# A change to a kernel

A Trainium2 kernel in raw Bass. Each change is traced through the code before it is run; then its result is given, and at the end why.

## The inputs

From the reference program:

~~~python
kernel_name = 'mk_macaron_d1_jaxref_r8_187b8b'
~~~

The reference program's inputs, by name, type and shape:

~~~text
L0_attn_x: float32 [4, 1024, 128]
L0_attn_Wq: float32 [128, 128]
L0_attn_Wk: float32 [128, 128]
L0_attn_Wv: float32 [128, 128]
L0_attn_Wo: float32 [128, 128]
L0_ffn_wqkv: float32 [2, 128, 1536]
L0_ffn_q_scale: float32 [2, 64]
L0_ffn_k_scale: float32 [2, 64]
L0_ffn_wo: float32 [2, 512, 128]
L0_ffn_ln_g: float32 [2, 128]
L0_ffn_ln_b: float32 [2, 128]
L0_ffn_w1: float32 [2, 128, 682]
L0_ffn_b1: float32 [2, 682]
L0_ffn_w2: float32 [2, 341, 128]
L0_ffn_b2: float32 [2, 128]
~~~

## The kernel

This version passes the check below. Parts that the changes do not touch are left out, as marked.

~~~python
from contextlib import ExitStack
import numpy as np
import concourse.bass as bass
from concourse import mybir
F32 = mybir.dt.float32
BF16 = mybir.dt.bfloat16
ALU = mybir.AluOpType
ACT = mybir.ActivationFunctionType
AX = mybir.AxisListType.X
P = 128
B, S = 4, 1024
NT = S // P
TOK = B * S
FH, FD = 8, 64
INNER = FH * FD
# ... lines 16 to 21 left out
CHN = [min(P, HID - P * j) for j in range(CH)]
GH, GD = 16, 8
LN_EPS = 1e-5
BLOCKS = 8
CW = TOK // BLOCKS
# ... lines 27 to 39 left out
class Count:
    def __init__(self, sem, per, by=1, first=1):
        self.sem, self.per, self.by, self.first = sem, per, by, first
    def at(self, layer, n, c):
        return (layer * NT + n) * (self.per * self.by) + (self.first + c * self.by)
def need(eng, count, layer, n, c):
    v = count.at(layer, n, c)
    if not isinstance(v, int) or v > count.first:
        eng.wait_ge(count.sem, v)
def program(nc, x, wqkv, qkscale, wo, w1, w2, cols, rope_cos, rope_sin, bandmask, identb_d, identf_d,
            gw, g_cos, g_sin, causal, stack_ones, out):
    ctx = ExitStack()
    with ctx:
        def sb(name, shape, dt=F32):
            return ctx.enter_context(nc.sbuf_tensor(name, shape, dt))
        def sem(name):
            return ctx.enter_context(nc.semaphore(name))
# ... lines 57 to 62 left out
        ones = sb("ones", [P, P])
# ... lines 64 to 66 left out
        eps = sb("eps", [P, 1])
# ... lines 68 to 80 left out
        qkn = sb("qkn", [P, 2, 2 * INNER])
        t1 = sb("t1", [P, 2, 2 * INNER])
        t2 = sb("t2", [P, 2, 2 * INNER])
# ... lines 84 to 92 left out
        h1 = sb("h1", [P, CW])
        hc = sb("hc", [P, CW])
        hq = sb("hq", [P, CW])
        rstd = sb("rstd", [P, CW])
        hn = sb("hn", [P, CW])
        gel = sb("gel", [P, CH, CW])
        act_t = sb("act_t", [P, CH, CW])
        ps = [ctx.enter_context(nc.psum_tensor(f"ps{i}", [P, 2, 512], F32)) for i in range(2)]
        psr = ctx.enter_context(nc.psum_tensor("psr", [P, 4, 512], F32))
        ps_qk, ps_s = ps
# ... lines 103 to 109 left out
        qst = [slots(t) for t in (prT[:].rearrange("p a u k -> p (a u k)"), qkn[:].rearrange("p a d -> p (a d)"),
# ... lines 111 to 113 left out
        parts = [t.bitcast(BF16)[:, 0:6 * CW].rearrange("p (a j t) -> p a j t", a=2, j=3)
                 for t in (qT[:].rearrange("p b j q -> p (b j q)"), oT[:].rearrange("p j b q -> p (j b q)"),
                           o_all[:, 0:3 * CW], o_all[:, 3 * CW:6 * CW])]
        resid = [t.rearrange("p (a t) -> p a t", a=2) for t in (sqk[:], o_all[:, 6 * CW:8 * CW])]
        y_flat, t1_flat, t2_flat = (t[:].rearrange("p a t -> p (a t)") for t in (y_in, t1, t2))
        def pT(kt, heads, lo, hi):
            n, c = S - kt * P, heads[0]
            if kt == 6:
                buf, at = y_flat, 3 * S
            elif kt == 7:
                buf, at = t2_flat, 3 * 512
            elif kt % 2 == 0:
                buf, at = y_flat, 0
            else:
                buf, at, c = (t1_flat, t2_flat)[c // 2], 0, c % 2
            return buf[:, at + c * n:at + (c + len(heads)) * n].rearrange("p (c n) -> p c n", n=n)[:, :, lo:hi]
        acc = ps_s
# ... lines 131 to 195 left out
        n_mean = sem("n_mean")
        n_cen = sem("n_cen")
        n_sq = sem("n_sq")
        n_var = sem("n_var")
        n_log = sem("n_log")
        n_rstd = sem("n_rstd")
        n_out = sem("n_out")
# ... lines 203 to 253 left out
        def steps(eng, step, layer0):
            for lay in range(layer0, layer0 + DEPTH):
                for n in range(2):
                    step((layer0, lay, n))
                with eng.Fori(2, NT - 1) as n:
# ... lines 259 to 270 left out
        def halves(m):
            return ((slice(0, 64), bass.ds(m * P, P)), (slice(64, P), bass.ds(m * P + 1, P)))
        def chunks(t):
            return t[:].rearrange("p a (c t) -> p (a c) t", t=CW)
# ... lines 275 to 307 left out
        def order(i):
# ... lines 309 to 311 left out
            for s, stream in enumerate(streams):
                at = 0.0
                for n, (cost, names) in enumerate(stream):
                    placed.append((at / whole[s] if whole[s] else n / 100, s, n, names))
                    at += cost
# ... lines 317 to 324 left out
        def max_slot(name):
            return psr[:, 2 * (RING1.index(name) % 2):2 * (RING1.index(name) % 2) + 2, :]
        def exp_slot(name):
            slot = SLOT2[RING2.index(name)]
            return ps_qk[:, slot, :] if slot < 2 else psr[:, slot - 2, :]
# ... lines 330 to 333 left out
        def max_slot_free(eng, name):
            at = RING1.index(name)
            if at >= 2:
                kind, g, *k = RING1[at - 2]
# ... lines 338 to 341 left out
        def exp_slot_free(eng, name):
            at = RING2.index(name)
            if SLOT2[at] >= 2 and GONE2[at] is None:
                eng.wait_ge(nT_sb, GROUPS)
            if GONE2[at] is not None:
                kind, g, k = RING2[GONE2[at]]
# ... lines 348 to 351 left out
        JOBS = [("v", 0), ("o2", 0), ("qkt", 0), ("qkt", 1), ("g", 0), ("g", 1), ("pt", 0), ("pt", 1), ("g", 2),
                ("v", 1), ("o2", 1), ("qkt", 2), ("qkt", 3), ("a", 0), ("a", 1), ("pt", 2), ("pt", 3), ("a", 2),
                ("v", 2), ("o2", 2), ("qkt", 4), ("qkt", 5), ("w2", 0), ("pt", 4), ("pt", 5), ("wo", 0),
                ("v", 3), ("o2", 3), ("qkt", 6), ("qkt", 7), ("mean", 0), ("pt", 6), ("pt", 7), ("var", 0), None, None]
        BANKS = 4
        FREED = {"qkt": qkt_sb, "pt": pt_sb, "o2": o2_sb, "g": gelu_done, "a": glu_done, "w2": yo_done, "wo": y1_done,
                 "mean": hc_done, "var": lnv_done}
        SLOT_LAG = {"qkt": (2, 1), "pt": (2, 2), "o2": (1, 3)}
        STEP_LAG = {"v": 0, "g": 2, "a": 2, "w2": 2, "wo": 1, "mean": 1, "var": 1}
        def bank(kind, number):
            return psr[:, JOBS.index((kind, number)) % BANKS, :]
        def bank_free(eng, cur, kind, number):
            at = JOBS.index((kind, number))
            for places in range(BANKS, 3 * len(JOBS), BANKS):
                gone, j = divmod(len(JOBS) - 1 - at + places, len(JOBS))
# ... lines 367 to 370 left out
                if kind_j in SLOT_LAG:
# ... lines 372 to 374 left out
                    done = per * ((slot - lag) % B) + half + 1
                else:
                    tile = back(cur, gone + STEP_LAG[kind_j])
                    done = number_j + 1
                if tile is not None:
                    if kind_j == "v":
                        need(eng, v_sb[number_j], *tile, 1)
                    else:
                        need(eng, FREED[kind_j], *tile, done)
# ... lines 384 to 386 left out
        def _(sp):
# ... lines 388 to 393 left out
            with sp.Fori(0, NT // 2) as i:
                for u in range(2):
                    sp.wait_ge(xt_ps, 2 * i + u + 1)
                    sp.dma_start(prT[:, u, 0:B, :], x[:, bass.ds((2 * i + u) * P, P), :].rearrange("b p d -> p b d")).then_inc(x_in[u], 16)
# ... lines 398 to 445 left out
            def store_parts(n):
# ... lines 447 to 450 left out
                heads, at = slice(b * GH, (b + 1) * GH), slice(u * CW, (u + 1) * CW)
                sp.dma_start(scratch_q[heads, :, :, at], parts[n % 4][:, 0, :, :]).then_inc(gparts_out[n % 4], 16)
                for j in range(3):
                    sp.dma_start(scratch_k[heads, j, :, at], parts[n % 4][:, 1, j, :]).then_inc(gparts_out[n % 4], 16)
            def load_ones(d):
                sp.dma_start(kst[d][9 * GD:9 * GD + 3, :, :],
                             stack_ones.unsqueeze(1).broadcast_to([3, GROUP, S])).then_inc(tail_in[d], 16)
            def load_stacks(g):
                if g >= DEEP:
                    sp.wait_ge(p2_ps, exp_count(g - DEEP, len(EXP_JOBS) - 1))
                for c in range(GROUP):
                    head = g * GROUP + c
                    q = scratch_q[head:head + 1, :, :, :].rearrange("o d j t -> (o d j) t").unsqueeze(0)
                    sp.dma_start(qst[g % DEEP][0:9 * GD, c, :], q.broadcast_to([3, 3 * GD, S])).then_inc(st_in[g % DEEP][c], 16)
                    k = scratch_k[head:head + 1, :, :, :].rearrange("o j d t -> (o j d) t").unsqueeze(1)
                    sp.dma_start(kst[g % DEEP][0:9 * GD, c, :], k.broadcast_to([3 * GD, 3, S])).then_inc(st_in[g % DEEP][c], 16)
            def store_max(g):
                sp.wait_ge(nT_sb, g + 1)
                for c in range(GROUP):
                    sp.dma_start(qst[g % DEEP][9 * GD:9 * GD + 3, c, :], nT[3 * NT * c:3 * NT * (c + 1), g % 2, :]).then_inc(nT_in[g % 2], 16)
            for b in range(B):
                need(sp, v_lo[b], DEPTH, 0, 1)
                need(sp, v_hi[b], DEPTH, 0, 0)
            for n in range(2 * B):
                store_parts(n)
                if n in (1, 3):
                    for k in (n - 1, n):
                        sp.wait_ge(gparts_out[k], 64)
                    load_ones(n // 2)
                    load_stacks(n // 2)
            for k in range(4):
                sp.wait_ge(gparts_out[k], 128)
            load_ones(2)
            load_stacks(2)
            store_max(0)
            for i in range(GROUPS):
                if 1 <= i < GROUPS - 2:
                    load_stacks(i + 2)
                if i + 1 < GROUPS:
                    store_max(i + 1)
            load_attention(DEPTH)
            load_wo(DEPTH)
            load_mlp(DEPTH)
            steps(sp, step, DEPTH)
            with sp.Fori(0, NT // 2) as i:
                for u in range(2):
                    sp.wait_ge(o_sb, 2 * i + u + 3)
                    sp.dma_start(out[:, bass.ds((2 * i + u) * P, P), :].rearrange("b p d -> p b d"), pr[:, u, 0:B, :]).then_inc(o_out[u], 16)
            for u in range(2):
                sp.wait_ge(o_out[u], 16 * (NT // 2 + 1))
        @block.tensor
        def _(pe):
            for c in credits["tensor"]:
                pe.sem_inc(c.sem, 1)
            pe.wait_ge(const_in, 96)
            pe.wait_ge(memsets, N_MEMSET)
            with pe.Fori(0, NT // 2) as i:
                for u in range(2):
                    pe.wait_ge(x_in[u], 16 * i + 16)
                    pe.wait_ge(xt_sb, 2 * i + u + 1)
                    for b in range(B):
# ... lines 512 to 525 stand in the diff
                def project_v(s):
                    bank_free(pe, cur, "v", s)
                    pe.matmul(bank("v", s), hs[:, s, :], wqkv_s[:, 2 * INNER:], start=True, stop=True).then_inc(v_ps.sem, 1)
                def project_qk(s):
                    if s == 0:
                        if isinstance(tile0[1], int) and tile0[1] == 0:
                            pe.wait_ge(wqkv_in, 16 * (tile0[0] + 1))
                        need(pe, hs_ready, *tile0, 1)
                    need(pe, qkn_done, *tile0, s)
                    for j in range(2):
                        last = pe.matmul(ps_qk[:, j, :], hs[:, s, :], wqkv_s[:, j * INNER:(j + 1) * INNER],
                                         start=True, stop=True)
                    last.then_inc(qk_ps.sem, 1)
                def turn_qk(s):
                    tile, b = item(cur, s, 1)
                    if tile is None:
                        return
                    for j in range(2):
                        need(pe, (rot_done, rotk_done)[j], *tile, b + 1)
                        bank_free(pe, cur, "qkt", 2 * s + j)
                        for i in range(PAIRS):
                            last = pe.transpose(bank("qkt", 2 * s + j)[:, i * P:(i + 1) * P],
                                                t1[:, b % 2, j * INNER + i * P:j * INNER + (i + 1) * P], identf[:])
                        last.then_inc(qkt_ps.sem, 1)
                def scores(s):
                    tile, b = item(cur, s, 1)
                    if tile is None:
                        return
                    need(pe, exp_done, *tile, b)
                    for i in range(2):
                        if i == 1:
                            need(pe, qkt_sb, *tile, 2 * b + 2)
                        pe.matmul(ps_s[:, i, :], identb[:], mask[:, bass.ds(tile[1], 1), :].broadcast_to([P, PAIRS, P]),
                                  start=True, stop=False, skip_group_check=True)
                    for j in range(PAIRS):
                        for w in range(2):
                            for i in range(2):
                                last = pe.matmul(ps_s[w * 64:(w + 1) * 64, i, j * P:(j + 1) * P],
                                                 qT[i * 64:(i + 1) * 64, b, j, w * 64:(w + 1) * 64],
                                                 kT[i * 64:(i + 1) * 64, b, j, w * WIN:w * WIN + P],
                                                 start=False, stop=(j == PAIRS - 1), skip_group_check=True)
                    last.then_inc(s_ps.sem, 1)
                def turn_probs(s):
                    tile, b = item(cur, s, 2)
                    if tile is None:
                        return
                    for h in range(2):
                        need(pe, p_norm, *tile, 2 * b + h + 1)
                        bank_free(pe, cur, "pt", 2 * s + h)
                        for i in range(4):
                            last = pe.transpose(bank("pt", 2 * s + h)[:, i * P:(i + 1) * P], pr[:, b % 2, 4 * h + i, :],
                                                identf[:])
                        last.then_inc(pt_ps.sem, 1)
                def weigh_values(s):
                    tile, b = item(cur, s, 3)
                    if tile is None:
                        return
                    need(pe, v_lo[b], *tile, 1)
                    need(pe, v_hi[b], *tile, 1)
                    bank_free(pe, cur, "o2", s)
# ... lines 586 to 626 left out
                def mean():
                    if tile1 is None:
                        return
                    need(pe, y1_done, *tile1, 1)
                    bank_free(pe, cur, "mean", 0)
                    pe.matmul(bank("mean", 0), ones[:], y_att[:, :, bass.ds(tile1[1] * P, P)], start=True, stop=True).then_inc(mean_ps.sem, 1)
                def variance():
                    if tile1 is None:
                        return
                    need(pe, hq_done, *tile1, 1)
                    bank_free(pe, cur, "var", 0)
                    pe.matmul(bank("var", 0), ones[:], hq[:], start=True, stop=True).then_inc(var_ps.sem, 1)
                for s in range(B):
# ... lines 640 to 651 left out
                    if s == 3:
                        mean()
# ... lines 654 to 663 left out
                    if s == 3:
                        variance()
# ... lines 666 to 671 left out
            pe.wait_ge(n_out, 1 + 2 * BLOCKS)
            for n in range(2 * B):
                z = y_in[:, n // 2, 1 + n % 2 * CW:1 + (n % 2 + 1) * CW]
                upto(pe, grot, 2 * n - 1)
                for j in range(2):
                    last = pe.matmul(ps_qk[:, j, :], gw_s[:, j, :], z, start=True, stop=True)
                last.then_inc(gqk_ps, 1)
                upto(pe, grot, 2 * n)
                for j in range(2):
                    last = pe.matmul(ps_s[:, j, :], gw_s[:, 2 + j, :], z, start=True, stop=True)
                last.then_inc(gqk_ps, 1)
                upto(pe, gv_sb, n - 1)
                for i in range(4):
                    last = pe.matmul(psr[:, n % 2, i * P:(i + 1) * P], z[:, i * P:(i + 1) * P], gw_s[:, 4, :],
# ... lines 686 to 717 left out
                for n, c in enumerate(heads):
                    own = where[:, n * (hi - lo):(n + 1) * (hi - lo)]
                    last = pe.matmul(own, kst[g % DEEP][0:9 * GD + 3, c, kt * P:(kt + 1) * P],
                                     qst[g % DEEP][0:9 * GD + 3, c, kt * P + lo:kt * P + hi], start=True, stop=lo > 0)
                    if lo == 0:
                        last = pe.matmul(own[:, 0:P], identb[:], causal_s[:, 1, :], start=False, stop=True)
                last.then_inc(p2_ps, 1)
            def products(g, kt, half):
                if kt == 0 and half == 0:
                    pe.wait_ge(vh_done, g + 1)
                    pe.wait_ge(zero_done, 1)
                if kt == 0:
                    upto(pe, acc_done, 2 * (g - 1) + half + 1)
                pe.wait_ge(p2_exp, exp_count(g, FIRST[kt + 1] - 1))
                lo = max(kt * P, half * 512)
                for c in range(GROUP):
                    last = pe.matmul(acc[32 * c:32 * c + VW, half, lo - half * 512:512], vh[:, g % 2, c, kt, :],
                                     pT(kt, (c,), lo - kt * P, (half + 1) * 512 - kt * P), start=(kt == 0),
                                     stop=(kt == 4 * half + 3), skip_group_check=True)
                last.then_inc(pv_ps if half else pv_lo, 1)
            def turn_products(g, half):
                exp_slot_free(pe, ("fin", g, half))
                pe.wait_ge(acc_done, 2 * g + half + 1)
                for t in range(4):
                    last = pe.transpose(exp_slot(("fin", g, half))[:, t * P:(t + 1) * P],
                                        acc_sb[:, half * 512 + t * P:half * 512 + (t + 1) * P], identf[:])
                last.then_inc(fin_ps, 1)
            for kind, g, *k in SCHEDULE:
                if kind == "max":
                    max_job(g, *k)
                if kind == "nT":
                    turn_maxima(g)
                if kind == "exp":
                    exp_job(g, *k)
                if kind == "pv":
                    products(g, *k)
                if kind == "fin":
                    turn_products(g, *k)
            with pe.Fori(0, NT // 2) as i:
                for u in range(2):
                    pe.wait_ge(w_stage, 2 * i + u + 1)
                    pe.wait_ge(w_tsb, 2 * i + u + 1)
                    for b in range(B):
                        last = pe.transpose(ps_qk[:, u, b * P:(b + 1) * P], t1[:, u, b * P:(b + 1) * P], identf[:])
                    last.then_inc(w_tps, 1)
                    pe.wait_ge(w_tsb, 2 * i + u + 3)
                    pe.wait_ge(w_done, 2 * i + u + 1)
                    pe.matmul(ps_s[:, u, :], gw_s[:, 5, :], t2[:, u, 0:CW], start=True, stop=True).then_inc(w_ps, 1)
            pe.wait_ge(w_done, NT + 2)
            norm(2, xf)
            steps(pe, step, DEPTH)
            with pe.Fori(0, NT // 2) as i:
                for u in range(2):
                    pe.wait_ge(o_stage, 2 * i + u + 1)
                    pe.wait_ge(o_sb, 2 * i + u + 1)
                    for b in range(B):
                        last = pe.transpose(ps_qk[:, u, b * P:(b + 1) * P], prT[:, u, b, :], identf[:])
                    last.then_inc(o_ps, 1)
        @block.vector
# ... lines 777 to 783 stand in the diff
            dve.memset(ones[:], 1.0 / P).then_inc(memsets, 1)
            dve.memset(eps[:], LN_EPS).then_inc(memsets, 1)
            dve.memset(tiny[:], 1e-37).then_inc(memsets, 1)
            for y in (y_in, y_att, y_mid):
                dve.memset(y[:, :, 0:1], 0.0).then_inc(memsets, 1)
            dve.memset(w2_s[:, 2, :], 0.0).then_inc(memsets, 1)
            dve.memset(hs[:], 0.0).then_inc(memsets, 1)
# ... lines 791 to 811 stand in the diff
                need(dve, qk_ps, lay, n, 0)
                if isinstance(n, int):
                    if lay % DEPTH:
                        need(dve, yo_done, lay - 1, n, 2)
                    else:
                        dve.wait_ge(n_out, 1 + BLOCKS * (2 * (lay // DEPTH) + 1))
                dve.tensor_copy(hs[:], y[:, :, bass.ds(n * P, P)]).then_inc(hs_ready.sem, 1)
            def step(cur):
                ahead, tile0, tile1, tile2 = (back(cur, d) for d in range(-1, 3))
                def sum_exponentials(s):
                    tile, b = item(cur, s, 2)
                    if tile is None:
                        return
                    need(dve, exp_done, *tile, b + 1)
                    dve.tensor_reduce(psum_e[:, b % 2, 0, :], pr[:, b % 2, :, :], axis=AX, op=ALU.add).then_inc(esum_done.sem, 1)
                def reciprocals(s):
                    tile, b = item(cur, s, 2)
                    if tile is None:
                        return
                    need(dve, esum_done, *tile, b + 1)
                    need(dve, p_norm, *tile, 2 * (b - 1))
                    dve.reciprocal(psum_e[:, b % 2, 1, :], psum_e[:, b % 2, 0, :]).then_inc(rsum_done.sem, 1)
                def keep_values(s):
                    if tile0 is None:
                        return
                    need(dve, v_ps, *tile0, s + 1)
                    need(dve, v_lo[s], *tile0, 1)
                    dve.tensor_copy(vown[:, s, :], bank("v", s)).then_inc(v_sb[s].sem, 1)
                def squares(s):
                    need(dve, sq_done, *tile0, s + 1)
                    dve.tensor_reduce(ss[:], sqk[:].rearrange("p (h d) -> p h d", d=FD), axis=AX,
                                      op=ALU.add).then_inc(ss_red.sem, 1)
                def normalise(s):
                    u = s % 2
                    need(dve, rn_done, *tile0, s + 1)
                    need(dve, t2_done, *tile0, 2 * s - 2)
                    need(dve, t1_done, *tile0, s - 1)
                    dve.scalar_tensor_tensor(out=qkn[:, u, :].rearrange("p (h d) -> p h d", d=FD),
                                             in0=rn[:].unsqueeze(2).broadcast_to([P, 2 * FH, FD]), scalar=1e12,
                                             in1=ps_qk[:].rearrange("p a (h d) -> p (a h) d", d=FD),
                                             op0=ALU.min, op1=ALU.mult).then_inc(qkn_done.sem, 1)
                def rope_cosines(s):
                    u = s % 2
                    need(dve, qkn_done, *tile0, s + 1)
                    need(dve, tab_scaled, *tile0, 2)
                    need(dve, qkt_ps, *tile0, 2 * (s - 2) + 2)
                    dve.tensor_tensor(t1[:, u, :].rearrange("p (a h d) -> p a h d", a=2, d=FD),
                                      qkn[:, u, :].rearrange("p (a h d) -> p a h d", a=2, d=FD),
                                      rope_n[:, 0, :, :].unsqueeze(2).broadcast_to([P, 2, FH, FD]),
                                      ALU.mult).then_inc(t1_done.sem, 1)
                def rope_sum(s):
                    u = s % 2
                    need(dve, t2_done, *tile0, 2 * s + 2)
                    need(dve, t1_done, *tile0, s + 1)
                    dve.tensor_tensor(t1[:, u, 0:INNER], t1[:, u, 0:INNER], t2[:, u, 0:INNER], ALU.add).then_inc(rot_done.sem, 1)
                def maxima(s):
                    tile, b = item(cur, s, 1)
                    if tile is None:
                        return
                    need(dve, s_ps, *tile, b + 1)
                    need(dve, exp_done, *tile, b - 1)
                    dve.tensor_reduce(nmax[:, b % 2, :], ps_s[:].rearrange("p a (u k) -> p (a u) k", k=P), axis=AX,
                                      op=ALU.max, negate=True).then_inc(max_done.sem, 1)
                def gated(j):
# ... lines 876 to 879 left out
                    dve.scalar_tensor_tensor(out=act_t[0:CHN[j], j, :], in0=bank("a", j)[0:CHN[j], :],
                                             scalar=cols_s[0:CHN[j], j:j + 1], in1=gel[0:CHN[j], j, :],
                                             op0=ALU.add, op1=ALU.mult).then_inc(glu_done.sem, 1)
                def layer_out():
# ... lines 884 to 888 left out
                    if lay % DEPTH == 0:
                        for rows, at in halves(m):
                            last = dve.scalar_tensor_tensor(out=y_mid[rows, :, at], in0=pv[rows], scalar=cols_s[rows, 8:9],
                                                            in1=y_att[rows, :, at], op0=ALU.add, op1=ALU.add)
# ... lines 893 to 895 left out
                    for rows, at in halves(m):
                        last = dve.scalar_tensor_tensor(out=hv[rows], in0=pv[rows], scalar=cols_s[rows, 8:9],
                                                        in1=y_att[rows, :, at], op0=ALU.add, op1=ALU.add)
                    last.then_inc(yo_done.sem, 1)
                    need(dve, yo_done, lay, m, 1)
                    xv = xT[:, :, bass.ds(m * P, P)]
                    dve.scalar_tensor_tensor(out=xv, in0=hv, scalar=0.5, in1=xv, op0=ALU.mult,
                                             op1=ALU.add).then_inc(yo_done.sem, 1)
                def attention_out():
# ... lines 905 to 909 left out
                    for rows, at in halves(m):
                        last = dve.tensor_tensor(y_att[rows, :, at], bank("wo", 0)[rows].rearrange("p (b t) -> p b t", b=B),
                                                 y[rows, :, at], ALU.add)
                    last.then_inc(y1_done.sem, 1)
                def centre():
# ... lines 915 to 919 left out
                    dve.tensor_tensor(hc[:].rearrange("p (b t) -> p b t", b=B), y_att[:, :, bass.ds(tile1[1] * P, P)],
                                      bank("mean", 0).rearrange("p (b t) -> p b t", b=B), ALU.subtract).then_inc(hc_done.sem, 1)
                def layer_norm():
# ... lines 923 to 926 left out
                    dve.tensor_tensor(hc[:], hc[:], rstd[:], ALU.mult).then_inc(hn_done.sem, 1)
# ... lines 928 to 930 left out
                    dve.tensor_scalar(hn[:], hc[:], cols_s[:, 6:7], cols_s[:, 7:8], ALU.mult,
# ... lines 932 to 973 left out
            def rotated(n, dst, src, tab, part):
                dve.wait_ge(gqk_ps, 2 * n + part + 1)
                upto(dve, gp1, n - 1)
                dve.tensor_tensor(v3(dst, n % 2), src[:], tab[:, n % 2 * CW:(n % 2 + 1) * CW].unsqueeze(1).broadcast_to([P, 2, CW]),
                                  ALU.mult).then_inc(grot, 1)
            def keep_projected_values(n):
                b, u = divmod(n, 2)
                dve.wait_ge(gv_ps, n + 1)
                dve.tensor_scalar(
                    v_all[:, b * S:(b + 1) * S].rearrange("p (h t d) -> p t h d", h=GH, t=NT)[:, 4 * u:4 * u + 4, :, :],
                    psr[:, u, :].rearrange("p (t h d) -> p t h d", t=4, d=GD), 1.0, None, ALU.mult).then_inc(gv_sb, 1)
            for n in range(2 * B + 1):
                if n < 2 * B:
                    rotated(n, t1, ps_qk, gcos, 0)
                if n > 0:
                    dve.wait_ge(gp1, n)
                    upto(dve, gp2, n - 2)
                    dve.tensor_tensor(resid[(n - 1) % 2], v3(t1, (n - 1) % 2), parts[(n - 1) % 4][:, :, 0, :],
                                      ALU.subtract).then_inc(gr1, 1)
                if n < 2 * B:
                    rotated(n, t2, ps_s, gsin, 1)
                if n > 0:
                    dve.wait_ge(gp2, n)
                    dve.tensor_tensor(parts[(n - 1) % 4][:, :, 2, :], resid[(n - 1) % 2], parts[(n - 1) % 4][:, :, 1, :],
                                      ALU.subtract).then_inc(gp3, 1)
# ... lines 999 to 1014 left out
            def split_maxima(g, op):
# ... lines 1016 to 1020 left out
                elif op == 1:
                    dve.wait_ge(n1_done, g + 1)
                    dve.tensor_tensor(nres[:], whole, part[:, :, 0, :], ALU.subtract).then_inc(r1_done, 1)
# ... lines 1024 to 1026 left out
                else:
                    dve.wait_ge(n2_done, g + 1)
                    dve.tensor_tensor(part[:, :, 2, :], nres[:], part[:, :, 1, :], ALU.subtract).then_inc(n3_done, 1)
            def keep_turned(g):
                dve.wait_ge(nT_ps, g + 1)
                if g >= 2:
                    dve.wait_ge(nT_in[g % 2], 64 * (g // 2))
                dve.tensor_copy(nT[:, g % 2, :], max_slot(("nT", g))[0:GROUP * 3 * NT, 0, 0:P // 2].bitcast(BF16)).then_inc(nT_sb, 1)
            def finish(g, half):
                where = exp_slot(("fin", g, half)).rearrange("p (t c w) -> p t c w", c=GROUP, w=32)
                dve.wait_ge(fin_ps, 2 * g + half + 1)
                upto(dve, o_done, 2 * g + half - 1)
                dve.reciprocal(orec[:, half, :, :], where[:, :, :, GD]).then_inc(orec_done, 1)
                dve.wait_ge(orec_done, 2 * g + half + 1)
                dve.tensor_tensor(
                    o_all[:, g * GROUP * NT * GD:(g + 1) * GROUP * NT * GD].rearrange("p (c t d) -> p t c d", c=GROUP, d=GD)[:, 4 * half:4 * half + 4, :, :],
                    where[:, :, :, 0:GD], orec[:, half, :, :].unsqueeze(3).broadcast_to([P, NT // 2, GROUP, GD]),
                    ALU.mult).then_inc(o_done, 1)
            for kind, g, *k in SCHEDULE:
                if kind == "max":
                    maxima_of(g, *k)
                if kind == "split":
                    split_maxima(g, *k)
                if kind == "nT":
                    keep_turned(g)
                if kind == "fin":
                    finish(g, *k)
            with dve.Fori(0, NT // 2) as i:
                for u in range(2):
                    dve.wait_ge(w_tps, 2 * i + u + 1)
                    dve.wait_ge(o_done, 2 * GROUPS)
                    dve.tensor_scalar(t1[:, u, 0:CW].rearrange("p (b h d) -> p b h d", b=B, d=GD),
                                      o_all.rearrange("p (b h t d) -> p b h t d", b=B, h=GH, d=GD)[:, :, :, bass.ds(2 * i + u, 1), :].rearrange("p b h o d -> p b h (o d)"),
                                      1.0, None, ALU.mult).then_inc(w_stage, 1)
                for u in range(2):
                    dve.wait_ge(w_ps, 2 * i + u + 1)
                    xv = xT[:, :, bass.ds((2 * i + u) * P, P)]
                    dve.tensor_tensor(xv, xv, ps_s[:, u, :].rearrange("p (b t) -> p b t", b=B), ALU.add).then_inc(w_done, 1)
            dve.wait_ge(w_done, NT + 2)
            for y in (y_in, y_att, y_mid):
                dve.memset(y[:, :, 0:1], 0.0).then_inc(zero_done, 1)
            dve.wait_ge(zero_done, 4)
            norm(2, xf, y_in, True)
            stage(DEPTH, 0)
            steps(dve, step, DEPTH)
            with dve.Fori(0, NT // 2) as i:
                for u in range(2):
                    dve.wait_ge(o_ps, 2 * i + u + 1)
                    dve.tensor_scalar(prT[:, u, 0:B, :], xT[:, :, bass.ds((2 * i + u) * P, P)], 1.0, None, ALU.mult).then_inc(o_stage, 1)
        @block.scalar
        def _(act):
            for c in credits["scalar"]:
                act.sem_inc(c.sem, 1)
            act.sem_inc(xt_sb, 2)
            act.sem_inc(o_sb, 2)
            act.wait_ge(memsets, N_MEMSET)
            with act.Fori(0, NT // 2) as i:
                for u in range(2):
                    act.wait_ge(xt_ps, 2 * i + u + 3)
# ... lines 1086 to 1103 stand in the diff
                    if tile0 is None:
                        return
                    need(act, v_ps, *tile0, s + 1)
                    need(act, v_lo[s], *tile0, 1)
                    act.activation(vown[:, s, :], bank("v", s), ACT.Copy).then_inc(v_sb[s].sem, 1)
                def keep_outputs(s):
                    tile, b = item(cur, s, 3)
                    if tile is None:
                        return
                    need(act, wo_ps, *tile, 0)
                    need(act, o2_ps, *tile, b + 1)
                    act.activation(oT[:, :, b, :], bank("o2", s).rearrange("p (j q) -> p j q", j=PAIRS),
                                   ACT.Copy).then_inc(o2_sb.sem, 1)
                def squares(s):
                    if tile0 is None:
                        return
                    need(act, qk_ps, *tile0, s + 1)
                    need(act, ss_red, *tile0, s)
                    act.activation(sqk[:], ps_qk[:].rearrange("p a c -> p (a c)"), ACT.Square).then_inc(sq_done.sem, 1)
                def inverse_norms(s):
                    if tile0 is None:
                        return
                    need(act, ss_red, *tile0, s + 1)
                    act.activation(lnss[:], ss[:], ACT.Ln, bias=tiny[:]).then_inc(rn_log.sem, 1)
                    need(act, rn_log, *tile0, s + 1)
                    act.activation(rn[:], lnss[:], ACT.Exp, scale=-0.5).then_inc(rn_done.sem, 1)
                def keep_qk(s):
                    tile, b = item(cur, s, 1)
                    if tile is None:
                        return
                    need(act, qkt_ps, *tile, 2 * b + 1)
                    act.activation(qT[:, b, :, :], bank("qkt", 2 * s).rearrange("p (j q) -> p j q", j=PAIRS),
                                   ACT.Copy).then_inc(qkt_sb.sem, 1)
                    need(act, qkt_ps, *tile, 2 * b + 2)
                    need(act, k_carry, *tile, b + 1)
                    act.activation(kT[:, b, :, WIN:WIN + P], bank("qkt", 2 * s + 1).rearrange("p (j t) -> p j t", j=PAIRS),
                                   ACT.Copy).then_inc(qkt_sb.sem, 1)
                def keep_probs(s):
                    tile, b = item(cur, s, 2)
                    if tile is None:
                        return
                    need(act, o2_ps, *tile, b - 1)
                    for h in range(2):
                        need(act, pt_ps, *tile, 2 * b + h + 1)
                        act.activation(prT[:, b % 2, 4 * h:4 * h + 4, :].rearrange("p u q -> p (u q)"),
                                       bank("pt", 2 * s + h), ACT.Copy).then_inc(pt_sb.sem, 1)
                def exponentials(s):
                    tile, b = item(cur, s, 1)
                    if tile is None:
                        return
                    u = b % 2
                    need(act, max_done, *tile, b + 1)
                    need(act, pt_ps, *tile, 2 * (b - 2) + 2)
                    for j in range(UNITS):
                        last = act.activation(pr[:, u, j, :], ps_s[:, j // 4, (j % 4) * P:(j % 4 + 1) * P], ACT.Exp,
                                              bias=nmax[:, u, j:j + 1])
                    last.then_inc(exp_done.sem, 1)
                def gelu(j):
                    if tile2 is None:
                        return
                    need(act, g_ps, *tile2, j + 1)
                    act.activation(gel[0:CHN[j], j, :], bank("g", j)[0:CHN[j], :], ACT.Gelu,
                                   bias=cols_s[0:CHN[j], 3 + j:4 + j]).then_inc(gelu_done.sem, 1)
                def square_centred():
# ... lines 1168 to 1170 left out
                    act.activation(hq[:], hc[:], ACT.Square).then_inc(hq_done.sem, 1)
                def deviation():
# ... lines 1173 to 1175 left out
                    act.activation(hq[:], bank("var", 0), ACT.Ln, bias=eps[:]).then_inc(lnv_done.sem, 1)
                    need(act, lnv_done, *tile1, 1)
                    act.activation(rstd[:], hq[:], ACT.Exp, scale=-0.5).then_inc(rstd_done.sem, 1)
# ... lines 1179 to 1206 left out
            for n in range(2 * B + 1):
# ... lines 1208 to 1210 left out
                if n < 2 * B:
# ... lines 1212 to 1214 left out
                    act.activation(parts[n % 4][:, :, 0, :], v3(t1, n % 2), ACT.Copy).then_inc(gp1, 1)
            act.wait_ge(gp3, 2 * B)
            def exponentials_of(g, k):
# ... lines 1218 to 1223 left out
                act.activation(pT(kt, heads, lo, hi), exp_slot(("exp", g, k))[:, 0:len(heads) * (hi - lo)].rearrange("p (c n) -> p c n", c=len(heads)),
                               ACT.Exp, scale=float(GD) ** -0.5).then_inc(p2_exp, 1)
# ... lines 1226 to 1237 left out
            with act.Fori(0, NT // 2) as i:
                for u in range(2):
                    act.wait_ge(w_tps, 2 * i + u + 3)
                    act.activation(t2[:, u, 0:CW], ps_qk[:, u, :], ACT.Copy).then_inc(w_tsb, 1)
# ... lines 1242 to 1244 left out
            with act.Fori(0, NT // 2) as i:
                for u in range(2):
                    act.wait_ge(o_ps, 2 * i + u + 3)
                    act.wait_ge(o_out[u], 16 * i + 16)
                    act.activation(pr[:, u, 0:B, :].rearrange("p b t -> p (b t)"), ps_qk[:, u, :], ACT.Copy).then_inc(o_sb, 1)
        @block.gpsimd
        def _(pool):
            for c in credits["gpsimd"]:
                pool.sem_inc(c.sem, 1)
            pool.sem_inc(xt_ps, 2)
            pool.sem_inc(o_ps, 2)
            for c in (w_tps, w_tsb, w_done):
                pool.sem_inc(c, 2)
            for u in range(2):
                pool.sem_inc(o_out[u], 16)
            def scale_tables(lay, n):
# ... lines 1261 to 1263 left out
                for i, tab in enumerate((ropec, ropes)):
                    pool.tensor_tensor(rope_n[:, i, :, :], tab[:, bass.ds(n, 1), :, :].rearrange("p o a d -> p (o a) d"),
                                       scl[:, i, :, :], ALU.mult).then_inc(tab_scaled.sem, 1)
            def step(cur):
                def carry_keys(tile, b):
                    pool.tensor_copy(kT[:, b, :, 0:WIN], kT[:, b, :, P:P + WIN]).then_inc(k_carry.sem, 1)
                for s in range(B):
# ... lines 1271 to 1273 left out
                    if tile is not None:
                        need(pool, rsum_done, *tile, b + 1)
                        for h in range(2):
                            half = pr[:, b % 2, 4 * h:4 * h + 4, :]
                            pool.tensor_tensor(half, half, psum_e[:, b % 2, 1, 4 * h:4 * h + 4].unsqueeze(2).broadcast_to([P, 4, P]),
                                               ALU.mult).then_inc(p_norm.sem, 1)
                    tile = back(cur, 0)
                    if tile is not None:
# ... lines 1282 to 1285 left out
                        for a in range(2):
                            src = qkn[:, u, :].rearrange("p (a h d) -> p a h d", a=2, d=FD)[:, :, :, (1 - a) * 32:(2 - a) * 32]
                            dst = t2[:, u, :].rearrange("p (a h d) -> p a h d", a=2, d=FD)[:, :, :, a * 32:(a + 1) * 32]
                            tab = rope_n[:, 1, :, a * 32:(a + 1) * 32].unsqueeze(2).broadcast_to([P, 2, FH, 32])
                            pool.tensor_tensor(dst, src, tab, ALU.mult).then_inc(t2_done.sem, 1)
# ... lines 1291 to 1294 left out
                        pool.tensor_tensor(t1[:, u, INNER:], t1[:, u, INNER:], t2[:, u, INNER:], ALU.add).then_inc(rotk_done.sem, 1)
                        carry_keys(tile, s)
            steps(pool, step, 0)
            for n in range(2 * B):
                pool.wait_ge(grot, 2 * n + 2)
                pool.tensor_tensor(t1[:, n % 2, :], t1[:, n % 2, :], t2[:, n % 2, :], ALU.add).then_inc(gsum, 1)
# ... lines 1301 to 1313 left out
def rope_tables():
# ... lines 1315 to 1320 left out
    scale = (base[None, :] ** power[:, None]).astype(np.float32)
    cos, sin = np.cos(freqs), np.sin(freqs)
    both = lambda a, b: np.stack([np.concatenate([a * scale * 8.0, b * scale * 8.0], 1),
                                  np.concatenate([a / scale, b / scale], 1)], 1)
# ... lines 1325 to 1339 left out
def kernel(L0_attn_x, L0_attn_Wq, L0_attn_Wk, L0_attn_Wv, L0_attn_Wo, L0_ffn_wqkv, L0_ffn_q_scale, L0_ffn_k_scale,
# ... lines 1341 to 1366 left out
    arrays["stack_ones"] = np.ones((3, S), ml_dtypes.bfloat16)
# ... lines 1368 to 1373 left out
~~~

## The check

Each version is built for the chip and then run in the instruction-level simulator with its race detector on. The run must end, and the outputs must be finite and agree with the reference within bounds. A version can fail by a data race, a semaphore race, a deadlock, NaN or inf, wrong values, a read of memory that it has not written, or a refusal by the build. The simulator fills memory that was never written with NaN and refuses most reads of bytes that still belong to an earlier tile.

## Change 1, to the kernel above

~~~diff
--- before.py
+++ after.py
@@ -512,14 +512,22 @@
                         last = pe.transpose(ps_qk[:, u, b * P:(b + 1) * P], prT[:, u, b, :], identf[:])
                     last.then_inc(xt_ps, 1)
             def norm(k, src):
-                with pe.Fori(0, BLOCKS // 4) as i:
-                    for u in range(4):
-                        pe.wait_ge(n_cen, 1 + k * BLOCKS + 4 * i)
-                        pe.matmul((ps_qk, ps_s)[u // 2][:, u % 2, :], ones[:], src[:, bass.ds((4 * i + u) * CW, CW)],
-                                  start=True, stop=True).then_inc(n_mean, 1)
-                    for u in range(4):
-                        pe.wait_ge(n_sq, k * BLOCKS + 4 * i + u + 1)
-                        pe.matmul(psr[:, u, :], ones[:], chunks(t1)[:, u, :], start=True, stop=True).then_inc(n_var, 1)
+                def mean(c):
+                    if c >= 4:
+                        pe.wait_ge(n_cen, k * BLOCKS + c - 3)
+                    pe.matmul((ps_qk, ps_s)[c % 4 // 2][:, c % 2, :], ones[:], src[:, c * CW:(c + 1) * CW],
+                              start=True, stop=True).then_inc(n_mean, 1)
+                def variance(c):
+                    pe.wait_ge(n_sq, k * BLOCKS + c + 1)
+                    if c >= 4:
+                        pe.wait_ge(n_log, k * BLOCKS + c - 3)
+                    pe.matmul(psr[:, c % 4, :], ones[:], chunks(t1)[:, c % 4, :], start=True, stop=True).then_inc(n_var, 1)
+                for c in range(4):
+                    mean(c)
+                for c in range(BLOCKS):
+                    variance(c)
+                    if c + 4 < BLOCKS:
+                        mean(c + 4)
             xf = xT[:, :, :].rearrange("p b t -> p (b t)")
             def step(cur):
                 tile0, tile1, tile2 = (back(cur, d) for d in range(3))
@@ -777,7 +785,6 @@
         def _(dve):
             for c in credits["vector"]:
                 dve.sem_inc(c.sem, 1)
-            dve.sem_inc(n_cen, 1)
             dve.sem_inc(n_out, 1)
             for buf in (kT[:], vown[:], vprev[:]):
                 dve.memset(buf, 0.0).then_inc(memsets, 1)
@@ -791,21 +798,24 @@
             dve.wait_ge(memsets, N_MEMSET)
             dve.wait_ge(const_in, 96)
             def norm(k, src, dst, skewed):
-                done = 1 + k * BLOCKS
-                with dve.Fori(0, BLOCKS // 4) as i:
-                    for u in range(4):
-                        dve.wait_ge(n_mean, k * BLOCKS + 4 * i + u + 1)
-                        dve.wait_ge(n_out, done + 4 * i)
-                        dve.tensor_tensor(chunks(qkn)[:, u, :], src[:, bass.ds((4 * i + u) * CW, CW)],
-                                          (ps_qk, ps_s)[u // 2][:, u % 2, :], ALU.subtract).then_inc(n_cen, 1)
-                    for u in range(4):
-                        dve.wait_ge(n_rstd, k * BLOCKS + 4 * i + u + 1)
-                        dve.wait_ge(n_cen, done + 4 * i + u + 1)
-                        for rows, at in ((slice(0, 64), 0), (slice(64, P), 1)) if skewed else ((slice(0, P), 1),):
-                            last = dve.tensor_tensor(
-                                dst[rows, bass.ds(2 * i + u // 2, 1), at + (u % 2) * CW:at + (u % 2 + 1) * CW].rearrange("p a t -> p (a t)"),
-                                chunks(qkn)[rows, u, :], chunks(t2)[rows, u, :], ALU.mult)
-                        last.then_inc(n_out, 1)
+                def centred(c):
+                    dve.wait_ge(n_mean, k * BLOCKS + c + 1)
+                    dve.tensor_tensor(chunks(qkn)[:, c % 4, :], src[:, c * CW:(c + 1) * CW],
+                                      (ps_qk, ps_s)[c % 4 // 2][:, c % 2, :], ALU.subtract).then_inc(n_cen, 1)
+                def scaled(c):
+                    dve.wait_ge(n_rstd, k * BLOCKS + c + 1)
+                    dve.wait_ge(n_cen, k * BLOCKS + c + 1)
+                    for rows, at in ((slice(0, 64), 0), (slice(64, P), 1)) if skewed else ((slice(0, P), 1),):
+                        at += c % 2 * CW
+                        last = dve.tensor_tensor(dst[rows, c // 2, at:at + CW], chunks(qkn)[rows, c % 4, :],
+                                                 chunks(t2)[rows, c % 4, :], ALU.mult)
+                    last.then_inc(n_out, 1)
+                for c in range(4):
+                    centred(c)
+                for c in range(BLOCKS):
+                    scaled(c)
+                    if c + 4 < BLOCKS:
+                        centred(c + 4)
             def stage(lay, n):
                 y = (y_in, y_mid)[lay % DEPTH]
                 dve.wait_ge(v_ps.sem, v_ps.at(lay, n, 0))
@@ -1086,18 +1096,21 @@
                     act.activation(xT[:, :, bass.ds((2 * i + u) * P, P)], ps_qk[:, u, :].rearrange("p (b t) -> p b t", b=B),
                                    ACT.Copy).then_inc(xt_sb, 1)
             def norm(k):
-                done = 1 + k * BLOCKS
-                with act.Fori(0, BLOCKS // 4) as i:
-                    for u in range(4):
-                        act.wait_ge(n_cen, done + 4 * i + u + 1)
-                        act.activation(chunks(t1)[:, u, :], chunks(qkn)[:, u, :], ACT.Square).then_inc(n_sq, 1)
-                    for u in range(4):
-                        act.wait_ge(n_var, k * BLOCKS + 4 * i + u + 1)
-                        act.wait_ge(n_out, done + 4 * i)
-                        act.activation(chunks(t2)[:, u, :], psr[:, u, :], ACT.Ln, bias=eps[:]).then_inc(n_log, 1)
-                    for u in range(4):
-                        act.wait_ge(n_log, k * BLOCKS + 4 * i + u + 1)
-                        act.activation(chunks(t2)[:, u, :], chunks(t2)[:, u, :], ACT.Exp, scale=-0.5).then_inc(n_rstd, 1)
+                def squared(c):
+                    act.wait_ge(n_cen, k * BLOCKS + c + 1)
+                    act.activation(chunks(t1)[:, c % 4, :], chunks(qkn)[:, c % 4, :], ACT.Square).then_inc(n_sq, 1)
+                def inverted(c):
+                    act.wait_ge(n_var, k * BLOCKS + c + 1)
+                    if c >= 4:
+                        act.wait_ge(n_out, 1 + k * BLOCKS + c - 3)
+                    act.activation(chunks(t2)[:, c % 4, :], psr[:, c % 4, :], ACT.Ln, bias=eps[:]).then_inc(n_log, 1)
+                    act.wait_ge(n_log, k * BLOCKS + c + 1)
+                    act.activation(chunks(t2)[:, c % 4, :], chunks(t2)[:, c % 4, :], ACT.Exp, scale=-0.5).then_inc(n_rstd, 1)
+                for c in range(BLOCKS + 3):
+                    if c < BLOCKS:
+                        squared(c)
+                    if c >= 3:
+                        inverted(c - 3)
             def step(cur):
                 tile0, tile1, tile2 = (back(cur, d) for d in range(3))
                 def keep_values(s):
~~~

### Trace

1. Hunks in order.
   - PE `norm`: the loop of two trips becomes `mean(c)` (banks `ps_qk`/`ps_s`, c % 4) and `variance(c)` (banks `psr[:, c % 4]`), with waits on `n_cen`, `n_sq` and now `n_log`.
   - DVE prologue: `dve.sem_inc(n_cen, 1)` is removed.
   - DVE `norm`: `centred(c)` writes `qkn` chunk c % 4. `scaled(c)` reads `qkn` and `t2` and writes `dst`. The `n_out` wait before centring is gone.
   - ACT `norm`: `squared(c)` writes `t1`; `inverted(c)` does Ln and Exp in `t2`. Squares run three blocks ahead.

2. Shapes. `qkn`, `t1` and `t2` have 2·1024 columns, and CW = 4096/8 = 512, so `chunks` gives 4 slots. `dst[rows, c // 2, at:at + CW]` is for c = 7: row 3, columns 1+512 to 1+1024, as in the old form with i = 1, u = 3. For rows 64 to 127 all operands start at partition 64. One matmul is 512 fp32, which is one bank. All are legal.

3. Does the `n_cen` base agree? The credit of 1 is gone, so after norm k the count is 8(k+1). `mean(4)` waits k·8+1, the end of `centred(0)`, the reader of `ps_qk[:, 0]`. `mean(7)` waits k·8+4, which is `centred(3)`. `squared(c)` and `scaled(c)` wait k·8+c+1. All match. `n_out` keeps its credit: `inverted(4)` waits 1+8k+1, which is `scaled(0)`, and the later `pe.wait_ge(n_out, 1 + 2 * BLOCKS)` still fits. No other printed line uses `n_cen`; omitted ones cannot be checked.

4. The first four means of a norm no longer wait. The old value 1+8k meant only that the previous norm's centring was over. For k = 2, `pe.wait_ge(w_done, NT + 2)` precedes the call and is far later than that. For k = 1 the lines before the call are left out, but the layers between wait on norm 0 through `stage`'s `n_out` wait. For k = 0 the old value was met by the credit. Nothing is lost here.

5. `psr` banks. `variance(4)` overwrites `psr[:, 0]`, last read by Ln of block 0. It waits `n_log` at 8k+1, which that Ln raises. `variance(7)` waits 8k+4, the Ln of block 3. Means use other banks, so no bank is shared by two engines at once.

6. `t1` slots. Does `squared(4)` overwrite slot 0 while `variance(0)` still reads it? ACT order is squared 0, 1, 2, 3, inverted 0, squared 4. `inverted(0)` waited `n_var` ≥ 8k+1, raised by `variance(0)`. In general `squared(c)` follows `inverted(c-4)`. Ordered.

7. `t2` slots. Ln of block 4 overwrites what `scaled(0)` reads; the `n_out` wait covers it. Exp waits `n_log` for its own Ln. `scaled(c)` waits `n_rstd` for Exp. Ordered.

8. Cycle check. `centred(4)` follows `scaled(0)`, which needs Exp 0, in ACT trip c = 3, before `squared(4)`. It also needs `mean(4)`, which stands behind `variance(0)` and needs `n_cen` ≥ 8k+1. `variance(4)` needs `n_sq` 8k+5, from `squared(4)`, and `n_log` 8k+1. The last ones: `squared(7)` needs `centred(7)`, which needs `scaled(3)`, which needs `inverted(3)` in trip c = 6. `inverted(7)` runs in trip 10 with `n_out` at 8k+5 from `scaled(3)`. Everything advances; each semaphore has one incrementing engine during the norm.

9. `qkn` slots. `centred(4)` writes slot 0, and earlier readers are `squared(0)` on ACT and `scaled(0)` on DVE.
   - ACT: `scaled(0)` waited `n_rstd` ≥ 8k+1. That Exp follows `n_var` 8k+1, which follows `variance(0)`'s wait on `n_sq` 8k+1. So `squared(0)` has finished.
   - DVE: what orders `centred(4)` after `scaled(0)`'s reads? The only wait in `centred(4)` is `n_mean` ≥ 8k+5. `mean(4)` waited `n_cen` ≥ 8k+1, which is `centred(0)`. Nothing in that chain follows an increment of `n_out`. The instruction right before `centred(4)` is the second half of `scaled(0)`, whose completion nobody awaits.

10. The removed wait `dve.wait_ge(n_out, done + 4 * i)` was exactly this one: on the second trip it was 1+8k+4, all four scalings complete, before slots 0 to 3 were written again. The same gap holds for c = 5, 6 and 7: `centred(5)` writes slot 1 directly behind `scaled(1)`, with only `n_mean` and `n_cen` based waits. `inverted(4)` does wait for `n_out`, but on ACT, and `centred(5)` does not depend on it.

11. Does queue order on the Vector engine close this? The Trainium skill's Vector engine page says a dependent read behind a write on that engine is not made safe by the DRAIN, and that an instruction which is not held may start earlier. It gives no such measurement for a write behind a read. On silicon the streaming order makes wrong data unlikely here. What counts is whether the detector takes queue order as an order.

12. How other printed lines treat the same pattern: `finish` has `upto(dve, o_done, 2 * g + half - 1)`, a semaphore that DVE itself raises, whose role is to protect `orec[:, half]` from being overwritten while the previous multiply reads it. `normalise` has `need(dve, t1_done, *tile0, s - 1)`, again raised by DVE, before `qkn[:, u, :]` is overwritten after `rope_cosines(s-2)` read it. `sum_exponentials` is covered through `exp_done`, `pt_ps`, `p_norm` and `rsum_done`. So overwrites behind a same-engine read have a completion wait in these places, which suggests but does not prove that it is required.

13. Remaining: `scaled` waits `n_cen` 8k+c+1 for its own engine's write of `qkn`, so the read behind a write is closed. Its two halves write disjoint partitions.

14. Weighing. Counts, banks and progress all hold, and values would be right. The one open place is `centred(c)` for c ≥ 4 against `scaled(c-4)` on `qkn` slot c % 4, present on every schedule and met first in norm 0 at block 4. If in-order issue on DVE suffices for the detector, the version would pass; the self-waits elsewhere make a reported data race more likely.

Verdict before the run: it fails with a data race (chance of passing: 36 in 100).

### Result

The version failed with a data race.

~~~text
RaceCondition: Single-core race (core 0)
WRITE(qkn) without proper synchronization with prior op READ(qkn) which is DVE instruction #16, but this WRITE is only synchronized with DVE instructions through #15.
Prior Instruction I-11607 : DVE TensorTensor wait:S[n_cen]>=1 out=[dt.float32@y_in_set:[[4100, 64], [1, 512]]] in=[dt.float32@qkn_set:[[2048, 64], [1, 512]], dt.float32@t2_set:[[2048, 64], [1, 512]]] op=AluOpType.mult 
Current Instruction I-11610 : DVE TensorTensor wait:S[n_mean]>=5 out=[dt.float32@qkn_set:[[2048, 128], [1, 512]]] in=[dt.float32@xT_set+2048:[[4096, 128], [1, 512]], dt.float32@ps0_set:[[1024, 128], [1, 512]]] op=AluOpType.subtract  update:S[n_cen]++1
~~~

## Trying a fix

Steps 9 and 10 found this fault: WRITE(qkn) in I-11610 is `centred(4)`, waiting only `n_mean` >= 5. READ(qkn) in I-11607, DVE instruction #16, is the first half of `scaled(0)`. The write is synchronized with DVE through #15 only.

~~~diff
--- before.py
+++ after.py
@@ -801,4 +801,6 @@
                 def centred(c):
                     dve.wait_ge(n_mean, k * BLOCKS + c + 1)
+                    if c >= 4:
+                        dve.wait_ge(n_out, 1 + k * BLOCKS + c - 3)
                     dve.tensor_tensor(chunks(qkn)[:, c % 4, :], src[:, c * CW:(c + 1) * CW],
                                       (ps_qk, ps_s)[c % 4 // 2][:, c % 2, :], ALU.subtract).then_inc(n_cen, 1)
~~~

With the credit of 1, `scaled(c - 4)` raises `n_out` to 1 + 8k + c - 3, so the new wait covers both halves of the reader for blocks 4 to 7. The awaited scaling already stands ahead in the same queue, so no cycle arises. Norms 1 and 2 start behind other waits, partly in left-out lines. A second race hidden behind the first is the remaining risk, and it looks small. Chance of passing: 90 in 100.

The patched version passed the check.

The run confirms that, with `wait_ge(n_out, 1 + k * BLOCKS + c - 3)` in `centred`, no race or deadlock remains in the check, in any of the norms; the patched version was not run on a chip. The patch cures the fault with one completion per reused slot. The three pipelined loops of the change stay.

## Why change 1 failed

The deciding rule comes from the message: a DVE write over bytes that an earlier DVE instruction reads needs a wait, direct or through a chain, that follows the completion of that read, or an explicit drain between the two, and queue order does not count for the detector. Before the change, `dve.wait_ge(n_out, done + 4 * i)` supplied it.

For the reported pair the chip is likely safe. By the Trainium skill's Vector engine model, an instruction whose start quadrant differs from the last one's is held until all earlier ones finish; the second half starts at partition 64 and `centred(4)` at 0. An unskewed norm has no such change. Neither was run on a chip.

The trace in hindsight. The forecast before the first run was right; steps 9 and 10 decide the case and hold on the missing order. One phrase in step 9 is false: "whose completion nobody awaits". `inverted(4)` waits `n_out` at 1+8k+1, as steps 7 and 10 say; it is DVE that never waits before `centred(4)`. Step 11 left out that the instruction is held here, since partition 64 is followed by partition 0, and its "unlikely" is a guess. The result settles its open doubt: queue order did not satisfy the detector. Step 4's account of norm 1 and step 3's remark on other `n_cen` uses rest partly on left-out lines. Step 14's claim that banks, progress and values hold was borne out only by the run of the patched version.

To carry over. When a loop is re-pipelined and a wait on the engine's own semaphore is dropped, check for each reused slot that the overwriting DVE instruction still waits, directly or through a chain, on the completion of the last DVE reader of that slot.
